# A change to a kernel

A Trainium2 kernel in raw Bass. Each change is traced through the code before it is run; then its result is given, and at the end why.

## The inputs

From the reference program:

~~~python
kernel_name = 'mk_gnn_resnorm_d2_gnn_r32_3bb84b'
~~~

The reference program's inputs, by name, type and shape:

~~~text
x: float32 [256, 768]
src: int32 [4096]
dst: int32 [4096]
L0_gnn_W1: float32 [768, 6144]
L0_gnn_a_src1: float32 [8, 768]
L0_gnn_a_dst1: float32 [8, 768]
L0_gnn_b1: float32 [6144]
L0_gnn_W2: float32 [6144, 768]
L0_gnn_a_src2: float32 [1, 768]
L0_gnn_a_dst2: float32 [1, 768]
L0_gnn_b2: float32 [768]
L1_gnn_W1: float32 [768, 1024]
L1_gnn_a_src1: float32 [4, 256]
L1_gnn_a_dst1: float32 [4, 256]
L1_gnn_b1: float32 [1024]
L1_gnn_g1: float32 [1024]
L1_gnn_be1: float32 [1024]
L1_gnn_Wr1: float32 [768, 1024]
L1_gnn_br1: float32 [1024]
L1_gnn_W2: float32 [1024, 768]
L1_gnn_a_src2: float32 [1, 768]
L1_gnn_a_dst2: float32 [1, 768]
L1_gnn_b2: float32 [768]
L1_gnn_g2: float32 [768]
L1_gnn_be2: float32 [768]
L1_gnn_Wr2: float32 [1024, 768]
L1_gnn_br2: float32 [768]
~~~

## The kernel

This version passes the check below. Parts that the changes do not touch are left out, as marked.

~~~python
from contextlib import ExitStack
import concourse.bass as bass
from concourse import mybir
ALU = mybir.AluOpType
ACT = mybir.ActivationFunctionType
F32 = mybir.dt.float32
F32R = mybir.dt.float32r
BF16 = mybir.dt.bfloat16
I32 = mybir.dt.int32
P = 128
N = 256
NT = N // P
D = 768
KD = D // P
H0 = 8
H1, C1 = 4, 256
HC = H1 * C1
KH = HC // P
E = 4096
ET = E // P
BANK = 512
SLOPE = 0.2
EPS = 1e-5
FAR = -1.0e30
CH = KD
# ... lines 26 to 30 left out
A_CONV2, A_GAT1A, A_GAT1B, A_GAT2 = H0, H0 + 1, H0 + 2, H0 + 3
HH = H1 // 2
HW = HH * C1
def block1_plan():
# ... lines 35 to 39 left out
    def group(what, part, k, width, who, slots, used):
# ... lines 41 to 45 left out
        for m, (slot, need) in enumerate(zip(slots, used)):
# ... lines 47 to 50 left out
            plan.append(dict(what=what, part=part, k=k + m, width=width, raw_group=g, raw_at=m * width,
                             first=m == 0, chunks=len(slots), free=free, full=16 * loads[g],
# ... lines 53 to 68 left out
    for i in range(0, 2 * KH, 2):
        slots, needs = [], []
        for j in (i, i + 1):
            slot = (j + 4) % CH
            slots.append(slot)
            if j < CH:
                lo, hi = D * slot // HW, (D * (slot + 1) - 1) // HW
# ... lines 76 to 81 left out
def build_gnn(nc, x, src, dst, b0_W1, b0_as1, b0_ad1, b0_b1, b0_W2, b0_as2, b0_ad2, b0_b2,
# ... lines 83 to 87 left out
    with ctx:
        def sb(name, shape, dt=F32):
            return ctx.enter_context(nc.sbuf_tensor(name, shape, dt))
        def sem(name):
            return ctx.enter_context(nc.semaphore(name))
        x_sb = sb("x_sb", [P, NT, D])
        xT_hi = sb("xT_hi", [P, KD, N], F32R)
        xT_lo = sb("xT_lo", [P, KD, N], F32R)
        counts = sb("counts", [P, NT, N])
        far = sb("far", [P, NT, N])
# ... lines 98 to 106 left out
        hs = sb("hs", [P, NT * HC])
        h_hi = sb("h_hi", [P, NT * HC], F32R)
        h_lo = sb("h_lo", [P, NT * HC], F32R)
# ... lines 110 to 112 left out
        zT_lo = sb("zT_lo", [P, KH, N], F32R)
        z = sb("z", [P, KH * N])
# ... lines 115 to 121 stand in the diff
        PAIRS = NT * H1
        a_s = sb("a_s", [P, PAIRS])
        a_d = sb("a_d", [P, PAIRS])
        a_d2 = sb("a_d2", [P, PAIRS])
# ... lines 126 to 131 stand in the diff
        rz = sb("rz", [P, PAIRS])
        stats = sb("stats", [P, NT, 2, 6])
# ... lines 134 to 148 left out
        ps = ctx.enter_context(nc.psum_tensor("ps", [P, 8 * BANK], F32))
        PROJ, ACC = 0, 3 * BANK
        S_AT, T_AT = 6 * BANK, 7 * BANK
        NAT_AT = [0, 6 * BANK]
        X1T_AT = [3 * BANK, 5 * BANK]
# ... lines 154 to 159 stand in the diff
        chunk_used = sem("chunk_used")
        first_loaded = sem("first_loaded")
# ... lines 162 to 166 left out
        att_loaded = sem("att_loaded")
# ... lines 168 to 179 left out
        far_done = sem("far_done")
        b1_ps = sem("b1_ps")
# ... lines 182 to 187 stand in the diff
        a_dst_done = sem("a_dst_done")
        scores_bc = sem("scores_bc")
        masked = sem("masked")
        top_done = sem("top_done")
        m_done = sem("m_done")
        bias_done = sem("bias_done")
        exps_done = sem("exps_done")
        emax_done = sem("emax_done")
        p_done = sem("p_done")
        rz_done = sem("rz_done")
        norm_done = sem("norm_done")
# ... lines 199 to 201 left out
        wt_ps = sem("wt_ps")
        wt_hi_done = sem("wt_hi_done")
# ... lines 204 to 210 stand in the diff
        nat_done = sem("nat_done")
        biased = sem("biased")
# ... lines 213 to 243 left out
        def slot_hi(c):
            return ring_hi[:, c * D:(c + 1) * D]
        def slot_lo(c):
            return ring_lo[:, c * D:(c + 1) * D]
        def raw_chunk(c):
            return raw[:, c // 2, (c % 2) * D:(c % 2 + 1) * D]
        def split_hi(eng, p, c, reused=True):
            if p is FIRST_PHASE and c == 0:
                eng.wait_ge(first_loaded, 16)
            elif c % 2 == 0 or p is FIRST_PHASE and c == 1:
                eng.wait_ge(raw_full[c // 2], 16 * p + 16)
            if reused:
                eng.wait_ge(chunk_used, CH * p + c - CH + 1)
            eng.activation(slot_hi(c), raw_chunk(c), ACT.Copy).then_inc(hi_done, 1)
# ... lines 258 to 263 left out
        def split_lo(eng, p, c):
            eng.wait_ge(hi_done, CH * p + c + 1)
            eng.tensor_tensor(slot_lo(c), raw_chunk(c), slot_hi(c).bitcast(F32), ALU.subtract)\
               .then_inc(lo_count(p, c)[0], 1)
        def split_hi1(eng, q):
            if q["first"]:
                eng.wait_ge(raw_full[q["raw_group"]], q["full"])
            eng.wait_ge(chunk_used, q["used"])
# ... lines 272 to 284 left out
        def heads_of(a):
            return HH if is_gat1(a) else 1
        def first_head(a):
            return HH * (a - A_GAT1A) if is_gat1(a) else 0
        def feat(t, a, i):
            if is_gat1(a):
                at = i * HC + (a - A_GAT1A) * HW
                return t[:, at:at + HW]
            return t[:, i * D:(i + 1) * D]
# ... lines 294 to 297 left out
        def source_at(a, i):
            if is_gat1(a):
                at = i * HC + (a - A_GAT1A) * HW
                return ps[:, at:at + HW]
            at = (ACC if isinstance(a, int) and a in (0, A_CONV2) else PROJ) + i * D
            return ps[:, at:at + D]
        def pT_at(a, k):
            return (2 - 2 * k + a - A_GAT1A) * BANK if is_gat1(a) else T_AT
# ... lines 306 to 318 stand in the diff
            return (t[:, k0:k1, i * P:(i + 1) * P],
                    ps[:, at:at + (k1 - k0) * P].rearrange("p (k n) -> p k n", n=P))
        def shift(i):
            at = NT * N + i * D
            return am[:].rearrange("p a b c -> p (a b c)")[:, at:at + D]
# ... lines 324 to 331 left out
        def scaled_late(a):
            return isinstance(a, int) and a >= A_CONV2
# ... lines 334 to 398 left out
        def _(pool):
# ... lines 400 to 408 left out
            def features_lo(a, tiles=range(NT)):
                for i in tiles:
                    pool.wait_ge(h_hi_done, 2 * a + i + 1)
                    pool.tensor_tensor(feat(h_lo, a, i), summed(a, i), feat(h_hi, a, i).bitcast(F32),
                                       ALU.subtract).then_inc(h_lo_done, 1)
            def phase_lo(p):
                for c in range(POOL_CH):
# ... lines 416 to 425 stand in the diff
                pool.tensor_tensor(x_sb[:, i, :], x_sb[:, i, :], rows_d[:, 3, :], ALU.add).then_inc(xb_done, 1)
            with pool.Fori(1, H0) as h:
# ... lines 428 to 463 left out
            pool.wait_ge(rows_loaded, 16 * 8)
            pool.tensor_tensor(rows_d[:, 2, :], rows_d[:, 2, :], rows_d[:, 3, :], ALU.add).then_inc(be_added, 1)
# ... lines 466 to 472 stand in the diff
                split_lo1(pool, q)
            features_lo(A_GAT2, tiles=(0,))
            for q in narrow[8:10]:
                split_lo1(pool, q)
            features_lo(A_GAT2, tiles=(1,))
# ... lines 478 to 483 left out
            pool.tensor_tensor(y1, y1, rows_d[:, 1, :], ALU.mult).then_inc(scaled, 1)
# ... lines 485 to 487 left out
        def _(act):
            def load_att(n, a_src, a_dst, width, reused=True):
                if reused:
                    act.wait_ge(a_dst_done, 2 * n)
                for half_at, v in ((0, a_src), (1, a_dst)):
                    act.dma_start(att[:, half_at * width:(half_at + 1) * width], v.partition_broadcast(P))\
                       .then_inc(att_loaded, 16)
# ... lines 495 to 502 left out
            for b in range(3):
                act.wait_ge(xT_ps, b + 1)
                act.activation(xT_hi[:, 2 * b:2 * b + 2, :].rearrange("p k n -> p (k n)"),
                               ps[:, (5 + b) * BANK:(6 + b) * BANK], ACT.Copy).then_inc(xT_hi_done, 1)
# ... lines 507 to 511 left out
            def features_copy(a, chunks, tile0=None, tiles=range(NT)):
                for i in tiles:
                    if i == 0 and tile0 is not None:
                        act.wait_ge(tile0_done, tile0)
# ... lines 516 to 527 stand in the diff
                act.activation(to, t, ACT.Identity, bias=offset[:, i:i + 1], scale=rstd[:, i:i + 1])\
                   .then_inc(act_normed, 1)
            y = [z[:, i * D:(i + 1) * D] for i in range(NT)]
            def exps(a):
                act.wait_ge(bias_done, 2 * a + 2)
                for k in range(first_head(a), first_head(a) + heads_of(a)):
                    for i in range(NT):
                        c = 2 * k + i
                        act.activation(e1[:, k, i, :], am[:, k, i, :], ACT.Exp, bias=bias1[:, c:c + 1])\
# ... lines 537 to 542 stand in the diff
                    at = pT_at(a, k)
                    act.activation(pT_hi[:, first_head(a) + k, :, :].rearrange("p j n -> p (j n)"),
                                   ps[:, at:at + 2 * N], ACT.Copy).then_inc(pT_hi_done, 1)
            def weights_tiles_hi(a):
# ... lines 547 to 611 stand in the diff
            head(H0 - 1, last=True)
            act.wait_ge(xb_done, NT)
            act.dma_start(rows_d[:, 3, :], b1_br2.partition_broadcast(P)).then_inc(rows_loaded, 16)
            def chunks_hi(first, end):
                for q in plan[first:end]:
# ... lines 617 to 627 left out
            for i in range(NT):
                for part in range(2):
                    act.wait_ge(x1T_ps, 2 * i + part + 1)
                    act.activation(*x1T_part(xT_hi, i, part), ACT.Copy).then_inc(x1T_hi_done, 1)
# ... lines 632 to 644 left out
            act.wait_ge(a_dst_done, before(A_GAT2))
            for half_at, v in ((0, b1_as2), (1, b1_ad2)):
                act.dma_start(att[:, half_at * D:(half_at + 1) * D], v[0:1, :].partition_broadcast(P))\
                   .then_inc(att_loaded, 16)
# ... lines 649 to 652 left out
            def h1_hi(half_at, i):
                act.wait_ge(h1T_ps, NT * half_at + i + 1)
                act.activation(*h1T_part(zT_hi, half_at, i), ACT.Copy).then_inc(h1T_hi_done, 1)
# ... lines 656 to 674 left out
        def _(pe):
            def pieces(i):
                return ((0, BANK, 0), (BANK, D, BANK)) if i == 0 else ((0, N, D), (N, D, 2 * BANK))
            def product(at, i, lhs_hi, lhs_lo, w_hi, w_lo, start, stop, bank2_wait=None, piece=None):
                last = None
                for n, (a, b) in enumerate(three(lhs_hi, lhs_lo, w_hi, w_lo)):
                    for lo, hi, to in pieces(i) if piece is None else pieces(i)[piece:piece + 1]:
                        if to == 2 * BANK and n == 0 and bank2_wait is not None:
                            pe.wait_ge(*bank2_wait)
                        last = pe.matmul(ps[:, at + to:at + to + hi - lo], a, b[:, lo:hi],
                                         start=start and n == 0 and to != D,
                                         stop=stop and n == PASSES - 1, skip_group_check=True)
                return last
            def chunk(p, c):
                pe.wait_ge(*lo_count(p, c))
            def node_tile(t, k, i):
                return t[:, k, i * P:(i + 1) * P]
            def keep_warm(times, at):
                for _ in range(times):
                    pe.matmul(ps[:, at:at + BANK], zeros[:, 0:P], zeros[:, :], start=True, stop=True)
# ... lines 695 to 703 stand in the diff
                    pe.wait_ge(z_lo_done, 3 * h + c // 2 + 1)
                chunk(p, c)
                for i in range(NT):
                    last = product(ACC, i, node_tile(zT_hi, c, i), node_tile(zT_lo, c, i),
                                   slot_hi(c), slot_lo(c), False, False)
                last.then_inc(chunk_used, 1)
            def scores(a):
                pe.wait_ge(a_src_done, before(a) + 2 * heads_of(a))
# ... lines 712 to 715 left out
                last.then_inc(scores_bc, 1)
            def weights(a):
                for k in range(heads_of(a)):
                    if scaled_late(a):
                        pe.wait_ge(p_done, before(a) + 2 * (k + 1))
                    else:
                        pe.wait_ge(norm_done, before(a) + 2 * (k + 1))
# ... lines 723 to 729 left out
            def weights_tiles(a):
                for i in range(NT):
                    pe.wait_ge(p_done, before(a) + i + 1)
                    for j in range(NT):
                        last = pe.transpose(ps[:, WT_AT[i] + j * P:WT_AT[i] + (j + 1) * P],
# ... lines 735 to 745 stand in the diff
                        for j in range(NT):
                            f = [feat(t, 0, j)[:, ch:ch + P] for t in (h_hi, h_lo)]
                            for n, (a, b) in enumerate(three(*f, pT_hi[:, 0, j, :], pT_lo[:, 0, j, :])):
                                last = pe.matmul(ps[:, at:at + N], a, b,
                                                 start=c == 0 and j == 0 and n == 0,
# ... lines 751 to 757 stand in the diff
                        w = [t[:, 0, j, i * P:(i + 1) * P] for t in (pT_hi, pT_lo)]
                        for n, (l, r) in enumerate(three(*w, feat(h_hi, a, j), feat(h_lo, a, j))):
                            for lo, hi in ((0, BANK), (BANK, D)):
                                last = pe.matmul(ps[:, NAT_AT[i] + lo:NAT_AT[i] + hi], l, r[:, lo:hi],
# ... lines 762 to 780 left out
            def count_edges():
                for i in range(NT):
                    for t in range(ET):
                        if i == 0 and t % per_home == 0:
                            pe.wait_ge(hot_done, 2 * (t + per_home))
                        last = pe.matmul(ps[:, (6 + i) * BANK:(6 + i) * BANK + N], hot(t, 1)[:, i * P:(i + 1) * P],
                                         hot(t, 0), start=t == 0, stop=t == ET - 1)
# ... lines 788 to 794 stand in the diff
                    pe.wait_ge(counts_copied, 2)
# ... lines 796 to 810 stand in the diff
                    accumulate(2 * h, h - 1, c)
                aggregate_T(h)
            rest_of_head(1)
            with pe.Fori(2, H0) as h:
# ... lines 815 to 820 left out
            for c in range(CH):
                if c % 2 == 0:
                    pe.wait_ge(z_lo_done, 3 * (H0 - 1) + c // 2 + 1)
                chunk(PHASES - 1, c)
                last = last_accumulate(c, 0)
# ... lines 826 to 835 stand in the diff
            keep_warm(15, idle)
            weights_tiles(A_CONV2)
            keep_warm(3, idle)
            aggregate(A_CONV2)
# ... lines 840 to 853 left out
            def wide_product(q, at, tiles=range(NT)):
# ... lines 855 to 862 left out
                if NT - 1 in tiles:
                    last.then_inc(chunk_used, 1)
# ... lines 865 to 872 left out
            for i in range(NT):
                for q in w1a:
# ... lines 875 to 878 left out
                    wide_product(q, 0, tiles=(i,))
            for q in w1b:
                if q["k"] == 1:
# ... lines 882 to 888 stand in the diff
                        for j in range(NT):
                            f = [feat(t, a, j)[:, k * C1:(k + 1) * C1] for t in (h_hi, h_lo)]
                            w = [t[:, first_head(a) + k, j, i * P:(i + 1) * P] for t in (pT_hi, pT_lo)]
                            for n, (l, r) in enumerate(three(*w, *f)):
# ... lines 893 to 902 left out
            def transpose_h1(half_at, i):
                pe.wait_ge(h1_done, NT * half_at + i + 1)
# ... lines 905 to 926 left out
            for q in w2[:H1_PART]:
                if q["k"] == 2:
                    transpose_h1(1, 0)
                narrow_product(q, 0, 1).then_inc(chunk_used, 1)
# ... lines 931 to 934 left out
                last = narrow_product(q, 0, 0)
            last.then_inc(tile0_done, 1)
# ... lines 937 to 943 stand in the diff
                if q["k"] == 1:
                    scores(A_GAT2)
# ... lines 946 to 949 left out
                last.then_inc(chunk_used, 1)
# ... lines 951 to 958 left out
            for q in wr2[H1_PART:]:
                narrow_product(q, 3 * BANK, 1, piece=0).then_inc(chunk_used, 1)
        @block.vector
        def _(dve):
            def input_lo(b):
                dve.wait_ge(xT_hi_done, b + 1)
                dve.tensor_tensor(xT_lo[:, 2 * b:2 * b + 2, :].rearrange("p k n -> p (k n)"),
                                  ps[:, (5 + b) * BANK:(6 + b) * BANK],
                                  xT_hi[:, 2 * b:2 * b + 2, :].rearrange("p k n -> p (k n)").bitcast(F32),
                                  ALU.subtract).then_inc(xT_lo_done, 1)
# ... lines 969 to 972 left out
            input_lo(1)
            input_lo(2)
# ... lines 975 to 981 stand in the diff
                    dve.tensor_scalar(hot(t, which), iota[:, :], edges_f[:, which, t:t + 1], None,
                                      ALU.is_equal).then_inc(hot_done, 1)
                if t == per_home - 1:
                    for c in range(POOL_CH, CH):
                        split_lo(dve, FIRST_PHASE, c)
            def dots(a, t, half_at, done, tiles=range(NT)):
                n = heads_of(a)
# ... lines 989 to 1002 stand in the diff
                   .then_inc(b2_added, 1)
            def both_dots(a, between=()):
                pairs = a + 1 if not isinstance(a, int) or a < A_GAT1B else a
                dve.wait_ge(att_loaded, 32 * pairs)
# ... lines 1007 to 1013 stand in the diff
                        for q in between if i == 0 else ():
                            split_lo1(dve, q)
                else:
                    dots(a, a_s, 0, a_src_done)
                    dots(a, a_d, 1, a_dst_done)
            def maxima(a):
                upto = before(a) + 2 * heads_of(a)
                first = first_head(a)
                small = slice(2 * first, 2 * (first + heads_of(a)))
                dve.wait_ge(a_dst_done, upto)
                dve.wait_ge(scores_bc, a + 1)
                dve.tensor_scalar(a_d2[:, small], a_d[:, small], SLOPE, None, ALU.mult)
                for k in range(heads_of(a)):
                    for i in range(NT):
                        c = 2 * (first + k) + i
                        dve.tensor_tensor_reduce(am[:, first + k, i, :], ps[:, s_at(a, k):s_at(a, k) + N],
                                                 far[:, i, :], 1.0, -3.0e38, ALU.add, ALU.max, mx[:, c:c + 1])\
# ... lines 1031 to 1048 stand in the diff
                        greater(g, k, i)
                    for i in range(NT):
# ... lines 1051 to 1066 stand in the diff
                dve.reciprocal(rz[:, small], zsum[:, small]).then_inc(rz_done, 1)
            def weights_lo(a):
                for k in range(heads_of(a)):
# ... lines 1070 to 1072 left out
                    dve.tensor_tensor(pT_lo[:, g, :, :].rearrange("p j n -> p (j n)"), ps[:, at:at + 2 * N],
                                      pT_hi[:, g, :, :].rearrange("p j n -> p (j n)").bitcast(F32),
                                      ALU.subtract).then_inc(pT_lo_done, 1)
            def weights_tiles_lo(a):
                for i in range(NT):
                    dve.wait_ge(wt_hi_done, tiles_before(a) + i + 1)
                    to, transposed = weights_tile(pT_lo, i)
                    dve.tensor_tensor(to, transposed, weights_tile(pT_hi, i)[0].bitcast(F32), ALU.subtract)\
# ... lines 1081 to 1104 stand in the diff
            both_dots(0)
            for i in range(NT):
                dve.wait_ge(counted, i + 1)
                dve.tensor_copy(counts[:, i, :], ps[:, (6 + i) * BANK:(6 + i) * BANK + N]).then_inc(counts_copied, 1)
            dve.wait_ge(counts_copied, NT)
            for i in range(NT):
                loops = counts[:, i, i * P:(i + 1) * P]
                dve.tensor_tensor(loops, loops, ident[:, :], ALU.add).then_inc(counts_done, 1)
# ... lines 1113 to 1138 stand in the diff
            def layer_mean(n, i, parts):
                dve.wait_ge(stats_done, parts)
# ... lines 1141 to 1148 left out
                else:
                    dve.tensor_scalar(ve[:, i:i + 1], mv[:, i, 1:2], EPS, None, ALU.add).then_inc(ve_done, 1)
# ... lines 1151 to 1163 left out
            dve.wait_ge(rz_done, A_CONV2 + 1)
# ... lines 1165 to 1169 left out
            for i in range(NT):
                dve.wait_ge(nat_done, i + 1)
                dve.scalar_tensor_tensor(y[i], ps[:, NAT_AT[i]:NAT_AT[i] + D], rz[:, i:i + 1], x_sb[:, i, :],
                                         ALU.mult, ALU.add).then_inc(biased, 1)
# ... lines 1174 to 1183 left out
            x1_lo(1, 1)
            def columns(half_at):
# ... lines 1186 to 1192 stand in the diff
                                      rows_hc[:, 3, columns(half_at)], ALU.add).then_inc(r_added, 1)
            both_dots(A_GAT1A, between=mine[3:6])
            maxima(A_GAT1A)
            normalise(A_GAT1A)
# ... lines 1197 to 1204 left out
            def biased_half(half_at, i):
                a = A_GAT1A + half_at
                dve.wait_ge(nat_done, 2 * NT + i + 1 - NT * (1 - half_at))
                for k in range(first_head(a), first_head(a) + HH):
                    dve.scalar_tensor_tensor(y1[i][:, k * C1:(k + 1) * C1],
                                             ps[:, i * HC + k * C1:i * HC + (k + 1) * C1],
                                             rz[:, 2 * k + i:2 * k + i + 1], rows_hc[:, 0, k * C1:(k + 1) * C1],
                                             ALU.mult, ALU.add).then_inc(biased, 1)
                dve.wait_ge(biased, NT + HH * (NT * half_at + i + 1))
                dve.bn_stats(stats[:, i, half_at, :], y1[i][:, columns(half_at)]).then_inc(stats_done, 1)
            dve.wait_ge(rz_done, A_GAT1A + 1)
# ... lines 1216 to 1219 left out
            dve.wait_ge(rz_done, A_GAT1B + 1)
            def h1_half(half_at, i):
                cols, n = columns(half_at), NT * half_at + i + 1
                t = y1[i][:, cols]
                dve.scalar_tensor_tensor(t, t, mv[:, i, 0:1], rows_hc[:, 1, cols],
                                         ALU.subtract, ALU.mult).then_inc(norm1, 1)
                dve.wait_ge(norm1, n)
                dve.wait_ge(rstd_done, NT + i + 1)
                dve.scalar_tensor_tensor(t, t, rstd[:, i:i + 1], rows_hc[:, 2, cols],
                                         ALU.mult, ALU.add).then_inc(norm2, 1)
                dve.wait_ge(norm2, n)
                dve.wait_ge(r_added, NT * half_at + i + 1)
                at = i * HC + half_at * HW
                dve.scalar_tensor_tensor(t, t, 0.0, hs[:, at:at + HW], ALU.max, ALU.add).then_inc(h1_done, 1)
            def h1_lo(half_at, i):
                dve.wait_ge(h1T_hi_done, NT * half_at + i + 1)
# ... lines 1236 to 1259 left out
            dve.wait_ge(rz_done, A_GAT2 + 1)
            dve.tensor_tensor(rz2[:, :], rz[:, 0:NT], rz[:, 0:NT], ALU.mult).then_inc(rz2_done, 1)
# ... lines 1262 to 1268 left out
            for i in range(NT):
# ... lines 1270 to 1277 left out
                else:
                    dve.wait_ge(scaled, 1)
                    dve.tensor_tensor(y[i], y[i], shift(i), ALU.add).then_inc(norm2, 1)
                dve.wait_ge(norm2, 2 * NT + i + 1)
                parts = (slice(0, D),) if i == 0 else (slice(N, D), slice(0, N))
                for n, cols in enumerate(parts):
# ... lines 1284 to 1287 left out
                    else:
                        dve.wait_ge(chunk_used, plan[-1]["n"] + 1)
# ... lines 1290 to 1300 left out
            for cols in OUT_HALVES:
                dve.tensor_scalar(x_sb[:, 1, cols], y[1][:, cols], mv[:, 1, 0:1], rstd[:, 1:2],
                                  ALU.subtract, ALU.mult).then_inc(out_ready, 1)
# ... lines 1304 to 1321 left out
~~~

## The check

Each version is built for the chip and then run in the instruction-level simulator with its race detector on. The run must end, and the outputs must be finite and agree with the reference within bounds. A version can fail by a data race, a semaphore race, a deadlock, NaN or inf, wrong values, a read of memory that it has not written, or a refusal by the build. The simulator fills memory that was never written with NaN and refuses most reads of bytes that still belong to an earlier tile. The race detector takes semaphore waits and drains, with what follows from them, as order. Queue order serves between TensorE's matmuls and transposes, except in the row-tile case below; on another engine it does not order a compute instruction's write after an earlier compute instruction's read, whatever the distance. It also counts as data races, when nothing orders them, two engines on one PSUM bank and 32-partition quadrant, reads included; two matmuls from different row tiles of one tiling mode into one bank and quadrant; and two Pool instructions in which different Q7 cores both read or both write the same 16 partitions, the cores being counted from each operand's start partition. A wait on an engine's compute instruction covers its earlier compute instructions. Most reads of SBUF or PSUM bytes last written under another tensor's name are refused, padding included.

## Change 1, to the kernel above

~~~diff
--- before.py
+++ after.py
@@ -115,7 +115,8 @@
         am = sb("am", [P, H1, NT, N])
         e1 = sb("e1", [P, H1, NT, N])
         e2 = sb("e2", [P, H1, NT, N])
-        b1_cols = sb("b1_cols", [P, H0 * KD])
+        b1_plus = sb("b1_plus", [P, H0 * KD])
+        b1_minus = sb("b1_minus", [P, H0 * KD])
         b1_rows = sb("b1_rows", [H0 * KD, P])
         rows_hc = sb("rows_hc", [P, 4, HC])
         rows_d = sb("rows_d", [P, 4, D])
@@ -126,6 +127,8 @@
         mx = sb("mx", [P, PAIRS])
         zc = sb("zc", [P, PAIRS])
         mm = sb("mm", [P, PAIRS])
+        cap1 = sb("cap1", [P, NT])
+        cap2 = sb("cap2", [P, NT])
         bias1 = sb("bias1", [P, PAIRS])
         bias2 = sb("bias2", [P, PAIRS])
         zsum = sb("zsum", [P, PAIRS])
@@ -154,6 +157,8 @@
         X1T_PARTS = [4, KD]
         H1_PART = KH // 2
         ELU_AT = [2 * BANK, 6 * BANK, 7 * BANK]
+        AM_AT = [T_AT, S_AT + N]
+        TOP_AT = T_AT + N
         raw_full = [sem(f"raw_full{g}") for g in range(RG)]
         hi_done = sem("hi_done")
         lo_by = {"pool": sem("lo_pool"), "dve": sem("lo_dve")}
@@ -182,6 +187,11 @@
         b1_ready = sem("b1_ready")
         xb_done = sem("xb_done")
         hs_done = sem("hs_done")
+        h_lo0_done = sem("h_lo0_done")
+        cap_done = sem("cap_done")
+        e_done = sem("e_done")
+        e_max_done = sem("e_max_done")
+        elu_relu = sem("elu_relu")
         h_hi_done = sem("h_hi_done")
         h_lo_done = sem("h_lo_done")
         a_src_done = sem("a_src_done")
@@ -204,7 +214,6 @@
         wt_lo_done = sem("wt_lo_done")
         agg_done = sem("agg_done")
         elu_exp = sem("elu_exp")
-        elu_neg = sem("elu_neg")
         z_done = sem("z_done")
         z_hi_done = sem("z_hi_done")
         z_lo_done = sem("z_lo_done")
@@ -306,13 +315,23 @@
         def s_at(a, k):
             return (a - A_GAT1A) * BANK + k * N if is_gat1(a) else S_AT
         def elu_at(h, q):
-            if isinstance(h, int) and h == 0:
-                return ELU_AT[(q + 1) % 3]
+            if isinstance(h, int) and h == 0 and q == 0:
+                return ACC
             return ELU_AT[q]
         def heads_before(a):
             return a if not isinstance(a, int) or a <= A_GAT1A else a + min(a - A_GAT1A, 2) * (HH - 1)
         def before(a):
             return 2 * heads_before(a)
+        def in_block0(a):
+            return not isinstance(a, int) or a < H0
+        def projected(h):
+            return CH if isinstance(h, int) and h == 0 else 2 * CH * h
+        def late(a):
+            return a - H0
+        def before_late(a):
+            return before(a) - 2 * H0
+        def am_at(i):
+            return ps[:, AM_AT[i]:AM_AT[i] + N]
         def x1T_part(t, i, part):
             k0, k1 = 0 if part == 0 else X1T_PARTS[0], X1T_PARTS[part]
             at = X1T_AT[i] + k0 * P
@@ -416,10 +435,8 @@
                     split_lo(pool, p, c)
             def head(h):
                 phase_lo(2 * h)
-                features_lo(h)
                 phase_lo(2 * h + 1)
             phase_lo(1)
-            features_lo(0)
             pool.wait_ge(b2_loaded, 16)
             pool.wait_ge(xT_ps, 3)
             for i in range(NT):
@@ -466,7 +483,7 @@
             pool.wait_ge(be_added, 1)
             pool.wait_ge(x1_done, 1)
             pool.wait_ge(act_normed, 1)
-            pool.wait_ge(exps_done, 2 * before(A_GAT2))
+            pool.wait_ge(exps_done, 2 * before_late(A_GAT2))
             for i in range(NT):
                 pool.tensor_tensor(shift(i), x_sb[:, i, :], rows_d[:, 2, :], ALU.add).then_inc(shifted, 1)
             for q in narrow[6:8]:
@@ -516,12 +533,16 @@
                     elif i == 0 or tile0 is not None:
                         act.wait_ge(chunk_used, chunks)
                     act.activation(feat(hs, a, i), source_at(a, i), ACT.Copy).then_inc(hs_done, 1)
+            def projected_hi(h):
+                act.wait_ge(a_dst_done, 2 * h + 2)
+                for i in range(NT):
+                    act.activation(feat(h_hi, h, i), source_at(h, i), ACT.Copy).then_inc(h_hi_done, 1)
             def features_hi(a, tiles=range(NT)):
                 for i in tiles:
                     if isinstance(a, int) and a == A_GAT2:
                         act.wait_ge(b2_added, i + 1)
                     else:
-                        act.wait_ge(hs_done, 2 * a + i + 1)
+                        act.wait_ge(hs_done, 2 * late(a) + i + 1)
                     act.activation(feat(h_hi, a, i), summed(a, i), ACT.Copy).then_inc(h_hi_done, 1)
             def layer_norm(n, i, to, t):
                 act.wait_ge(offset_done, ON_ACT.index((n, i)) + 1)
@@ -537,6 +558,12 @@
                            .then_inc(exps_done, 1)
                         act.activation(e2[:, k, i, :], am[:, k, i, :], ACT.Exp, bias=bias2[:, c:c + 1],
                                        scale=SLOPE).then_inc(exps_done, 1)
+            def exps0(h):
+                act.wait_ge(bias_done, 2 * h + 2)
+                for i in (1, 0):
+                    act.activation(e1[:, 0, i, :], am_at(i), ACT.Exp, bias=bias1[:, i:i + 1]).then_inc(e_done, 1)
+                    act.activation(am_at(i), am_at(i), ACT.Exp, bias=bias2[:, i:i + 1], scale=SLOPE)\
+                       .then_inc(e_done, 1)
             def weights_hi(a):
                 for k in range(heads_of(a)):
                     act.wait_ge(pT_ps, pT_before(a) + k + 1)
@@ -547,65 +574,57 @@
                 for i in range(NT):
                     act.wait_ge(wt_ps, tiles_before(a) + i + 1)
                     act.activation(*weights_tile(pT_hi, i), ACT.Copy).then_inc(wt_hi_done, 1)
-            def elu(h, first=False):
+            def elu(h):
                 for q in range(3):
                     act.wait_ge(agg_done, 3 * h + q + 1)
-                    if not first:
-                        act.wait_ge(z_lo_done, 3 * h + q - 2)
                     for c in range(2):
                         t = 2 * q + c
                         at = elu_at(h, q) + c * N
-                        act.activation(z[:, t * N:(t + 1) * N], ps[:, at:at + N], ACT.Exp,
-                                       bias=b1_cols[:, bass.ds(KD * h + t, 1)]).then_inc(elu_exp, 1)
+                        act.activation(z[:, t * N:(t + 1) * N], ps[:, at:at + N], ACT.Relu,
+                                       bias=b1_minus[:, bass.ds(KD * h + t, 1)], scale=-1.0).then_inc(elu_relu, 1)
                     if q >= 1:
                         elu_hi(h, q - 1)
+                    act.wait_ge(elu_relu, 6 * h + 2 * q + 2)
+                    pair = z[:, 2 * q * N:(2 * q + 2) * N]
+                    act.activation(pair, pair, ACT.Exp, scale=-1.0).then_inc(elu_exp, 1)
                 elu_hi(h, 2)
             def elu_hi(h, q):
                 act.wait_ge(z_done, 6 * h + 2 * q + 2)
+                at = elu_at(h, q)
                 act.activation(zT_hi[:, 2 * q:2 * q + 2, :].rearrange("p k n -> p (k n)"),
-                               z[:, 2 * q * N:(2 * q + 2) * N], ACT.Copy).then_inc(z_hi_done, 1)
+                               ps[:, at:at + 2 * N], ACT.Copy, bias=-1.0).then_inc(z_hi_done, 1)
             def att_for(h, last=False):
                 if last:
                     load_att(h, b0_as2[0:1, :], b0_ad2[0:1, :], D)
                 else:
                     load_att(h, att_row(b0_as1, h), att_row(b0_ad1, h), D)
             def softmax_and_elu(h, last=False):
-                for c in (0, 1):
-                    split_hi(act, 2 * h + 1, c)
+                projected_hi(h)
+                exps0(h)
                 att_for(h + 1, last)
-                exps(h)
-                for c in (2, 3):
+                for c in range(4):
                     split_hi(act, 2 * h + 1, c)
                 weights_hi(h)
                 for c in (4, 5):
                     split_hi(act, 2 * h + 1, c)
                 elu(h)
             def head(h, last=False):
-                for c in range(CH - 1):
+                for c in range(CH):
                     split_hi(act, 2 * h, c)
-                features_copy(h, 2 * CH * h)
-                split_hi(act, 2 * h, CH - 1)
-                features_hi(h)
                 softmax_and_elu(h, last)
-            for c in range(4):
+            for c in range(CH):
                 split_hi(act, 1, c)
-            features_copy(0, CH)
-            for c in (4, 5):
-                split_hi(act, 1, c)
-            features_hi(0)
+            projected_hi(0)
             att_for(1)
             for c in (0, 1, 2):
                 split_hi(act, 2, c)
-            exps(0)
+            exps0(0)
             split_hi(act, 2, 3)
             weights_hi(0)
-            act.wait_ge(h_lo_done, 2)
-            features_copy(1, 2 * CH)
-            act.wait_ge(b1_ready, 1)
-            elu(0, first=True)
+            act.wait_ge(b1_ready, 2)
+            elu(0)
             split_hi(act, 2, 4)
             split_hi(act, 2, 5)
-            features_hi(1)
             softmax_and_elu(1)
             with act.Fori(2, H0 - 1) as h:
                 head(h)
@@ -695,9 +714,11 @@
             def project_chunk(p, h, c, loop=False, at=PROJ):
                 chunk(p, c)
                 for i in range(NT):
-                    wait = (z_done, 6 * h - 4) if c == 0 and i == 1 and loop else None
-                    last = product(at, i, node_tile(xT_hi, c, i), node_tile(xT_lo, c, i),
-                                   slot_hi(c), slot_lo(c), c == 0, c == CH - 1, wait)
+                    by_piece = c == 0 and i == 1 and loop
+                    for piece in (0, 1) if by_piece else (None,):
+                        wait = (z_lo_done, 3 * h - 2) if by_piece else None
+                        last = product(at, i, node_tile(xT_hi, c, i), node_tile(xT_lo, c, i),
+                                       slot_hi(c), slot_lo(c), c == 0, c == CH - 1, wait, piece=piece)
                 last.then_inc(chunk_used, 1)
             def accumulate(p, h, c):
                 if c % 2 == 0:
@@ -735,11 +756,9 @@
                                             e2[:, 0, i, j * P:(j + 1) * P], ident[:, :])
                     last.then_inc(wt_ps, 1)
             def aggregate_T(h):
-                pe.wait_ge(h_lo_done, 2 * h + 2)
+                pe.wait_ge(h_lo0_done, 2 * h + 2)
                 pe.wait_ge(pT_lo_done, h + 1)
                 for q in range(3):
-                    if elu_at(h, q) == ELU_AT[0] and isinstance(h, int) and h == 0:
-                        pe.wait_ge(hs_done, 4)
                     for c in range(2):
                         ch = (2 * q + c) * P
                         at = elu_at(h, q) + c * N
@@ -751,7 +770,7 @@
                                                  stop=j == NT - 1 and n == PASSES - 1, skip_group_check=True)
                     last.then_inc(agg_done, 1)
             def aggregate(a):
-                pe.wait_ge(h_lo_done, 2 * a + 2)
+                pe.wait_ge(h_lo_done, 2 * late(a) + 2)
                 for i in range(NT):
                     pe.wait_ge(wt_lo_done, tiles_before(a) + i + 1)
                     for j in range(NT):
@@ -788,7 +807,7 @@
                     last.then_inc(counted, 1)
             for c in range(CH):
                 if c == 0:
-                    pe.wait_ge(b1_ready, 1)
+                    pe.wait_ge(b1_ready, 2)
                 if c == 2:
                     count_edges()
                 if c == 3:
@@ -796,15 +815,19 @@
                     scores(0)
                 project_chunk(1, 1, c)
             weights(0)
-            pe.wait_ge(hs_done, NT)
-            for b in range(3):
+            def clear_acc(b):
                 pe.matmul(ps[:, ACC + b * BANK:ACC + (b + 1) * BANK], zeros[:, 0:P], zeros[:, :],
                           start=True, stop=False, skip_group_check=True)
+            pe.wait_ge(h_lo0_done, NT)
+            clear_acc(1)
+            clear_acc(2)
             aggregate_T(0)
+            pe.wait_ge(z_lo_done, 1)
+            clear_acc(0)
             def rest_of_head(h):
                 for c in range(CH):
-                    if c == 2:
-                        pe.wait_ge(z_done, 6 * h)
+                    if c == 1:
+                        pe.wait_ge(z_lo_done, 3 * h)
                         scores(h)
                     if c == 5:
                         weights(h)
@@ -826,10 +849,10 @@
             last.then_inc(tile0_done, 1)
             for c in range(CH):
                 last_accumulate(c, 1, piece=1)
-            pe.wait_ge(hs_done, 2 * A_CONV2 + 1)
+            pe.wait_ge(hs_done, 2 * late(A_CONV2) + 1)
             for c in range(CH):
                 last_accumulate(c, 1, piece=0).then_inc(chunk_used, 1)
-            pe.wait_ge(z_done, 6 * H0)
+            pe.wait_ge(z_lo_done, 3 * H0)
             idle = PROJ
             keep_warm(8, idle)
             scores(A_CONV2)
@@ -882,7 +905,7 @@
                     scores(A_GAT1A)
                 wide_product(q, 0)
             def aggregate_half(a):
-                pe.wait_ge(h_lo_done, 2 * a + 2)
+                pe.wait_ge(h_lo_done, 2 * late(a) + 2)
                 pe.wait_ge(pT_lo_done, pT_before(a) + HH)
                 for i in range(NT):
                     for k in range(HH):
@@ -937,7 +960,7 @@
             pe.wait_ge(h1T_lo_done, 4)
             for q in w2[H1_PART:]:
                 narrow_product(q, 0, 1, piece=1)
-            pe.wait_ge(hs_done, 2 * A_GAT2 + 1)
+            pe.wait_ge(hs_done, 2 * late(A_GAT2) + 1)
             for q in w2[H1_PART:]:
                 narrow_product(q, 0, 1, piece=0).then_inc(chunk_used, 1)
             for q in wr2[:H1_PART]:
@@ -975,7 +998,8 @@
             dve.wait_ge(edges_loaded, 32)
             dve.tensor_copy(edges_f[:, :, :], edges[:, :, :]).then_inc(edges_cast, 1)
             dve.wait_ge(b1_ps, 1)
-            dve.tensor_copy(b1_cols[:, :], ps[:, BANK:BANK + H0 * KD]).then_inc(b1_ready, 1)
+            dve.tensor_scalar(b1_plus[:, :], ps[:, BANK:BANK + H0 * KD], 1.0, None, ALU.add).then_inc(b1_ready, 1)
+            dve.tensor_scalar(b1_minus[:, :], ps[:, BANK:BANK + H0 * KD], -1.0, None, ALU.mult).then_inc(b1_ready, 1)
             dve.wait_ge(edges_cast, 2)
             for t in range(ET):
                 for which in range(2):
@@ -989,14 +1013,18 @@
                 w, row = (C1, HC) if n > 1 else (D, D)
                 junk = (e1, e2)[half_at][:].rearrange("p a b c -> p (a b c)")
                 for i in tiles:
-                    if half_at == 0:
-                        dve.wait_ge(hs_done, 2 * a + i + 1)
+                    if half_at == 0 and in_block0(a):
+                        dve.wait_ge(chunk_used, projected(a))
+                    elif half_at == 0:
+                        dve.wait_ge(hs_done, 2 * late(a) + i + 1)
+                    of = source_at(a, i) if in_block0(a) else feat(hs, a, i)
                     for k in range(first_head(a), first_head(a) + n):
                         at = (k * NT + i) * w if n > 1 else i * D
                         dve.tensor_tensor_reduce(junk[:, at:at + w],
-                                                 feat(hs, a, i)[:, (k - first_head(a)) * w:(k - first_head(a) + 1) * w],
+                                                 of[:, (k - first_head(a)) * w:(k - first_head(a) + 1) * w],
                                                  att[:, half_at * row + k * w:half_at * row + (k + 1) * w],
-                                                 1.0, 0.0, ALU.mult, ALU.add, t[:, 2 * k + i:2 * k + i + 1])\
+                                                 1.0 - SLOPE if in_block0(a) and half_at else 1.0, 0.0,
+                                                 ALU.mult, ALU.add, t[:, 2 * k + i:2 * k + i + 1])\
                            .then_inc(done, 1)
             def add_b2(i):
                 dve.tensor_tensor(summed(A_GAT2, i), feat(hs, A_GAT2, i), rows_d[:, 0, :], ALU.add)\
@@ -1007,7 +1035,7 @@
                 if isinstance(a, int) and a in (A_CONV2, A_GAT1A, A_GAT2):
                     for i in range(NT):
                         if a == A_GAT2 and i == 0:
-                            dve.wait_ge(hs_done, 2 * a + 1)
+                            dve.wait_ge(hs_done, 2 * late(a) + 1)
                             add_b2(0)
                         dots(a, a_s, 0, a_src_done, tiles=(i,))
                         dots(a, a_d, 1, a_dst_done, tiles=(i,))
@@ -1031,18 +1059,18 @@
                            .then_inc(masked, 1)
                 dve.wait_ge(masked, upto)
                 dve.tensor_tensor(zc[:, small], mx[:, small], a_d[:, small], ALU.add).then_inc(top_done, 1)
-                dve.wait_ge(top_done, a + 1)
+                dve.wait_ge(top_done, late(a) + 1)
                 dve.scalar_tensor_tensor(mm[:, small], zc[:, small], SLOPE, zc[:, small], ALU.mult, ALU.max)\
                    .then_inc(m_done, 1)
-                dve.wait_ge(m_done, a + 1)
+                dve.wait_ge(m_done, late(a) + 1)
                 dve.tensor_tensor(bias1[:, small], a_d[:, small], mm[:, small], ALU.subtract).then_inc(bias_done, 1)
                 dve.tensor_tensor(bias2[:, small], a_d2[:, small], mm[:, small], ALU.subtract).then_inc(bias_done, 1)
             def normalise(a):
                 def greater(g, k, i):
-                    dve.wait_ge(exps_done, 2 * before(a) + 4 * k + 2 * (i + 1))
+                    dve.wait_ge(exps_done, 2 * before_late(a) + 4 * k + 2 * (i + 1))
                     dve.tensor_tensor(e1[:, g, i, :], e1[:, g, i, :], e2[:, g, i, :], ALU.max)\
                        .then_inc(emax_done, 1)
-                by_tile = scaled_late(a) and heads_of(a) == 1
+                by_tile = heads_of(a) == 1
                 for k in range(heads_of(a)):
                     g = first_head(a) + k
                     for i in () if by_tile else range(NT):
@@ -1051,16 +1079,47 @@
                         c = 2 * g + i
                         if by_tile:
                             greater(g, k, i)
-                        dve.wait_ge(emax_done, before(a) + 2 * k + i + 1)
+                        dve.wait_ge(emax_done, before_late(a) + 2 * k + i + 1)
                         dve.scalar_tensor_tensor(e2[:, g, i, :], e1[:, g, i, :], 1.0, counts[:, i, :], ALU.mult,
                                                  ALU.mult, accum_out=zsum[:, c:c + 1]).then_inc(p_done, 1)
-                if scaled_late(a):
-                    return
-                inverse_sums(a)
-                dve.wait_ge(rz_done, a + 1)
+            def dots0(h):
+                dve.wait_ge(att_loaded, 32 * (h + 1))
+                dots(h, a_s, 0, a_src_done)
+                dots(h, a_d, 1, a_dst_done, tiles=(0,))
+                dve.wait_ge(scores_bc, h + 1)
+                dots(h, a_d, 1, a_dst_done, tiles=(1,))
+            def masked_maxima(h):
                 for i in range(NT):
-                    dve.tensor_scalar(am[:, 0, i, :], e2[:, 0, i, :], rz[:, i:i + 1], None,
-                                      ALU.mult).then_inc(norm_done, 1)
+                    dve.tensor_tensor_reduce(am_at(i), ps[:, S_AT:S_AT + N], far[:, i, :], 1.0, -3.0e38,
+                                             ALU.add, ALU.max, ps[:, TOP_AT + i:TOP_AT + i + 1]).then_inc(masked, 1)
+                dve.wait_ge(masked, 2 * h + 2)
+                dve.wait_ge(a_dst_done, 2 * h + 2)
+                top = ps[:, TOP_AT:TOP_AT + NT]
+                d = a_d[:, 0:NT]
+                dve.scalar_tensor_tensor(cap1[:, :], top, -SLOPE, d, ALU.mult, ALU.add).then_inc(cap_done, 1)
+                dve.scalar_tensor_tensor(cap2[:, :], top, -1.0, d, ALU.mult, ALU.subtract).then_inc(cap_done, 1)
+                dve.wait_ge(cap_done, 2 * h + 2)
+                dve.scalar_tensor_tensor(bias1[:, 0:NT], top, -1.0, cap1[:, :], ALU.mult, ALU.min)\
+                   .then_inc(bias_done, 1)
+                dve.scalar_tensor_tensor(bias2[:, 0:NT], top, -SLOPE, cap2[:, :], ALU.mult, ALU.min)\
+                   .then_inc(bias_done, 1)
+            def projected_lo(h):
+                for i in range(NT):
+                    dve.wait_ge(h_hi_done, 2 * h + i + 1)
+                    dve.tensor_tensor(feat(h_lo, h, i), source_at(h, i), feat(h_hi, h, i).bitcast(F32),
+                                      ALU.subtract).then_inc(h_lo0_done, 1)
+            def normalised(h):
+                for n, i in enumerate((1, 0)):
+                    dve.wait_ge(e_done, 4 * h + 2 * n + 2)
+                    dve.tensor_tensor(am_at(i), am_at(i), e1[:, 0, i, :], ALU.max).then_inc(e_max_done, 1)
+                    dve.wait_ge(e_max_done, 2 * h + n + 1)
+                    dve.scalar_tensor_tensor(am_at(i), am_at(i), 1.0, counts[:, i, :], ALU.mult, ALU.mult,
+                                             accum_out=zsum[:, i:i + 1]).then_inc(p_done, 1)
+                inverse_sums(h)
+                dve.wait_ge(rz_done, h + 1)
+                for i in range(NT):
+                    dve.tensor_scalar(am[:, 0, i, :], am_at(i), rz[:, i:i + 1], None, ALU.mult)\
+                       .then_inc(norm_done, 1)
             def inverse_sums(a):
                 dve.wait_ge(p_done, before(a) + 2 * heads_of(a))
                 small = slice(2 * first_head(a), 2 * (first_head(a) + heads_of(a)))
@@ -1081,24 +1140,22 @@
                        .then_inc(wt_lo_done, 1)
             def elu(h):
                 for q in range(3):
-                    pair = z[:, 2 * q * N:(2 * q + 2) * N]
-                    dve.wait_ge(elu_exp, 6 * h + 2 * q + 2)
-                    dve.tensor_scalar(pair, pair, 1.0, -1.0, ALU.min, ALU.add).then_inc(elu_neg, 1)
-                    dve.wait_ge(elu_neg, 3 * h + q + 1)
+                    dve.wait_ge(elu_exp, 3 * h + q + 1)
                     for c in range(2):
                         t = 2 * q + c
-                        dve.scalar_tensor_tensor(z[:, t * N:(t + 1) * N],
-                                                 ps[:, elu_at(h, q) + c * N:elu_at(h, q) + (c + 1) * N],
-                                                 b1_cols[:, bass.ds(KD * h + t, 1)], z[:, t * N:(t + 1) * N],
+                        at = elu_at(h, q) + c * N
+                        dve.scalar_tensor_tensor(ps[:, at:at + N], ps[:, at:at + N],
+                                                 b1_plus[:, bass.ds(KD * h + t, 1)], z[:, t * N:(t + 1) * N],
                                                  ALU.add, ALU.max).then_inc(z_done, 1)
                     if q >= 1:
                         elu_lo(h, q - 1)
                 elu_lo(h, 2)
             def elu_lo(h, q):
                 dve.wait_ge(z_hi_done, 3 * h + q + 1)
+                at = elu_at(h, q)
                 hi = zT_hi[:, 2 * q:2 * q + 2, :].rearrange("p k n -> p (k n)")
-                dve.tensor_tensor(zT_lo[:, 2 * q:2 * q + 2, :].rearrange("p k n -> p (k n)"),
-                                  z[:, 2 * q * N:(2 * q + 2) * N], hi.bitcast(F32), ALU.subtract)\
+                dve.scalar_tensor_tensor(zT_lo[:, 2 * q:2 * q + 2, :].rearrange("p k n -> p (k n)"),
+                                         ps[:, at:at + 2 * N], -1.0, hi.bitcast(F32), ALU.add, ALU.subtract)\
                    .then_inc(z_lo_done, 1)
             for c in range(POOL_CH, CH):
                 split_lo(dve, 1, c)
@@ -1113,26 +1170,25 @@
             dve.wait_ge(counts_done, NT)
             dve.tensor_scalar(far[:, :, :], counts[:, :, :], 0.0, FAR, ALU.is_equal, ALU.mult).then_inc(far_done, 1)
             dve.wait_ge(far_done, 1)
-            def softmax_and_elu(h, phase=None, dotted=False):
-                if not dotted:
-                    both_dots(h)
-                maxima(h)
+            def softmax_and_elu(h, phase=None):
+                dots0(h)
+                masked_maxima(h)
                 if phase is not None:
                     split_lo(dve, phase, CH - 1)
-                normalise(h)
+                projected_lo(h)
+                normalised(h)
                 weights_lo(h)
                 for c in range(POOL_CH, CH):
                     split_lo(dve, 2 * h + 1, c)
                 elu(h)
-            maxima(0)
-            normalise(0)
+            dve.wait_ge(scores_bc, 1)
+            masked_maxima(0)
+            projected_lo(0)
+            normalised(0)
             weights_lo(0)
-            dve.wait_ge(att_loaded, 32 * 2)
-            dots(1, a_s, 0, a_src_done)
             elu(0)
             split_lo(dve, 2, POOL_CH)
-            dots(1, a_d, 1, a_dst_done)
-            softmax_and_elu(1, phase=2, dotted=True)
+            softmax_and_elu(1, phase=2)
             with dve.Fori(2, H0) as h:
                 split_lo(dve, 2 * h, POOL_CH)
                 softmax_and_elu(h, phase=2 * h)
@@ -1186,7 +1242,7 @@
                 return slice(half_at * HW, (half_at + 1) * HW)
             def residual(half_at):
                 dve.wait_ge(chunk_used, plan[(3 + half_at) * KD - 1]["n"] + 1)
-                dve.wait_ge(h_lo_done, 2 * (A_GAT1A + half_at) + 2)
+                dve.wait_ge(h_lo_done, 2 * late(A_GAT1A + half_at) + 2)
                 for i in range(NT):
                     at = 4 * BANK + i * HC + half_at * HW
                     dve.tensor_tensor(hs[:, at - 4 * BANK:at - 4 * BANK + HW], ps[:, at:at + HW],
~~~

### Trace

1. Inventory, in diff order.
- Buffers: `b1_cols` becomes `b1_plus` and `b1_minus`; `cap1` and `cap2` are new.
- PSUM: `AM_AT` names bank 7 columns 0..255 and bank 6 columns 256..511; `TOP_AT` is bank 7 column 256.
- Semaphores: `h_lo0_done`, `cap_done`, `e_done`, `e_max_done`, `elu_relu` are added; `elu_neg` goes.
- Helpers: `elu_at(0, 0)` is now bank 3; `late`, `before_late`, `projected`, `am_at` are new.
- Pool: `features_lo` leaves block 0; the `exps_done` target is rebased.
- ACT: `projected_hi`, `exps0`, a new `elu`, and a new chunk order.
- PE: the bank 2 wait is by piece on `z_lo_done`; `aggregate_T` waits `h_lo0_done`; `clear_acc` is split; `scores` moves to c == 1; late waits are rebased.
- DVE: `dots` reads PSUM in block 0; `dots0`, `masked_maxima`, `projected_lo`, `normalised` and a new `elu` appear.

2. Bias tables. DVE writes both from bank 1 and raises `b1_ready` to 2. PE waits 2 before writing bank 1, and ACT waits 2 before `elu(0)`. DVE reads `b1_plus` after `elu_exp`, which follows ACT's wait. Both writes are ordered with their readers. Growth is 208 bytes per partition, so a space sum is skipped.

3. Rebased counts. `late(A_CONV2)` is 0, so `hs_done` targets start at 1, matching block 0's lost increments. For `A_GAT2`, `heads_before` is 11 + 2 = 13, `before` is 26 and `before_late` is 10. The Pool target is 20: 4 exponentials from conv2 and 16 from four heads. `masked`, `bias_done`, `p_done` and `rz_done` keep their rate per block 0 head; `top_done` and `m_done` start at 1. The printed counts agree.

4. Softmax algebra. With t the top and D = 0.8d, `cap1` = D - 0.2t and `bias1` = min(-t, D - 0.2t), which is d - m. `cap2` = -t - D and `bias2` = min(-0.2t, -t - D), which is 0.2d - m. Each instruction has only one tensor in PSUM. The values are right.

5. ELU. Relu(-x - b), then Exp with scale -1, gives exp(min(v, 0)). The max with v + 1 gives ELU + 1, and both hi and lo subtract 1. ACT waits `elu_relu` at 6h + 2q + 2 before its in-place Exp. DVE writes the bank after `elu_exp` 3h + q + 1, ACT reads it after `z_done`, and DVE reads it after `z_hi_done`. Could the next head's Relu overwrite `z` early? `elu_hi(h, 2)` has waited for `z_done` 6h + 6, so that write is ordered.

6. PE. For head 2, bank 2 waits `z_lo_done` 3·2 - 2 = 4, which is head 1's first pair; for head 7 it waits 19, head 6's first pair. The piece at D never starts; tile 0's start in bank 1 has cleared its bits, so it overwrites. `scores(1)` waits for 3, the end of head 0's use of banks 6 and 7. `clear_acc(0)` follows `z_lo_done` 1, after the last read of bank 3 by head 0's ELU. The loop call of `project_chunk` is left out, but its old wait of 6h - 4 fits h as the projected head.

7. Progress. ACT's `split_hi(2h, 5)` needs `chunk_used` 12h, the end of projection h. The DVE dots need that same count, and PE's `scores(h)` at c == 1 needs only those dots and `z_lo_done` 3h. `dots0` waits `scores_bc` after issuing tile 0 of `a_d`; PE needs only `a_src_done` for it. No cycle is visible.

8. Projection reads. Is the raw PSUM projection shared safely by ACT and DVE? `projected_hi(h)` waits for `a_dst_done` 2h + 2, then issues tile 0 and tile 1. `projected_lo(h)` for i = 0 runs `dve.wait_ge(h_hi_done, 2 * h + i + 1)`, that is 2h + 1, which covers ACT's tile 0 only. Take h = 0 at ACC = 1536. Tile 0 is 1536..2303: bank 3 and the lower half of bank 4. Tile 1 is 2304..3071: the upper half of bank 4 and bank 5. So DVE may read bank 4 for tile 0 while ACT reads bank 4 for tile 1, in the same quadrants.

9. Does anything else order those two? DVE's preceding waits in `masked_maxima` are on its own counters and `scores_bc`. ACT's tile 1 copy waits on nothing later than `a_dst_done` 2. Neither waits for the other. The page on PSUM says that two engines on one bank and quadrant collide even when both read and the columns are disjoint. For h = 1 the same happens in bank 1: 512..767 against 768..1023; middle head 4 and last head 7 repeat it. This is a bank race.

10. `exps0`. The first `act.activation(e1[:, 0, i, :], am_at(i), ...)` reads `am_at(i)`. The next activation writes `am_at(i)` with no wait between them. Its `e_done` increment is waited on only by DVE. ACT queue order does not put a write after an earlier read under this check, so for i = 1 and again for i = 0 this is a second unordered pair. The new ELU has a wait for its own in-place step; this place has none.

11. Neighbours in banks 6 and 7. DVE's first `normalised` pass uses bank 6 after `e_done` 4h + 2, while ACT is on bank 7. The transposes into bank 7 wait for `norm_done` 2h + 2, after the last `am_at` and top reads. These accesses are separated.

12. Weighing. Algebra, counts and progress hold on the printed lines. Two ordering faults remain: the bank shared by the two projection tiles, and the ACT overwrite of `am_at` after an unguarded read. Both are present from head 0, before any output is compared. The forecast is a data race, the shared bank 4 or the `am_at` overwrite being reported first.

Verdict before the run: it fails with a data race (chance of passing: 8 in 100).

### Result

The version failed with a data race.

~~~text
PsumBankConflict: PSUM bank conflict (core 0): DVE READ(ps) and the earlier Activation READ(ps) both use PSUM bank 4, partitions 0-31, and nothing orders them: the earlier instruction is Activation instruction #24 and engine DVE is only synchronized with Activation instructions through #23.
Prior Instruction I-427 : ACT Activation out=[dt.float32r@h_hi_set+768:[[2048, 128], [1, 768]]] in=[dt.float32@ps_set+2304:[[4096, 128], [1, 768]], 0, 1, 0] func=ActivationFunctionType.Copy  update:S[h_hi_done]++1
Current Instruction I-2500 : DVE TensorTensor wait:S[h_hi_done]>=1 out=[dt.float32r@h_lo_set:[[2048, 128], [1, 768]]] in=[dt.float32@ps_set+1536:[[4096, 128], [1, 768]], dt.float32@h_hi_set:[[2048, 128], [1, 768]]] op=AluOpType.subtract  update:S[h_lo0_done]++1
~~~

## Trying a fix

Steps 8 and 9 found this: #24 is the copy of tile 1 from ps+2304, while the DVE subtraction at ps+1536 waits only for `h_hi_done` 1, instruction #23, and both read bank 4. Step 10's unordered overwrite of `am_at(i)` in `exps0` is mended as well.

~~~diff
--- before.py
+++ after.py
@@ -561,6 +561,7 @@
             def exps0(h):
                 act.wait_ge(bias_done, 2 * h + 2)
-                for i in (1, 0):
+                for n, i in enumerate((1, 0)):
                     act.activation(e1[:, 0, i, :], am_at(i), ACT.Exp, bias=bias1[:, i:i + 1]).then_inc(e_done, 1)
+                    act.wait_ge(e_done, 4 * h + 2 * n + 1)
                     act.activation(am_at(i), am_at(i), ACT.Exp, bias=bias2[:, i:i + 1], scale=SLOPE)\
                        .then_inc(e_done, 1)
@@ -1106,5 +1107,5 @@
             def projected_lo(h):
                 for i in range(NT):
-                    dve.wait_ge(h_hi_done, 2 * h + i + 1)
+                    dve.wait_ge(h_hi_done, 2 * h + NT)
                     dve.tensor_tensor(feat(h_lo, h, i), source_at(h, i), feat(h_hi, h, i).bitcast(F32),
                                       ALU.subtract).then_inc(h_lo0_done, 1)
~~~

DVE now starts on the projection only after both ACT copies of that head, so the shared banks 4 and 1 are read by one engine at a time. ACT gives both copies without needing `h_lo0_done`, so no cycle arises. The `e_done` targets 4h + 1 and 4h + 3 match four increments per head, and each orders the overwrite after its read. No buffer is added. What remains is a hidden fault in lines left out or in later heads. Chance of passing: 80 in 100.

The patched version passed the check.

The pass confirms that the race is cured; it was not run on a chip. The need of the `e_done` wait is not proven. The forecast's "DVE now starts on the projection only after both ACT copies" is false: `dots` reads it before the copies, and only `projected_lo` follows them. Given up is the overlap of tile 0's subtraction with tile 1's copy.

## Why change 1 failed

The deciding rule is in the message and the Trainium skill's PSUM page: two engines on one bank and quadrant collide, even when both read disjoint columns. Before the change the features were copied from PSUM to `hs`, and DVE's `dots` read that copy in SBUF, so no wait per tile had to separate ACT and DVE inside a bank here.

On a chip the page measured wrong read data and error 1004 where such reads overlap. Here ACT starts in bank 4 while DVE has 512 columns of bank 3 to read first. The page rates suggest they may miss each other in time, but nothing guarantees it. Not run on a chip.

The trace in hindsight. Steps 8 and 9 decided it, and the reported pair is theirs. Step 9 misplaces one wait: `masked_maxima` has no wait on `scores_bc`. That wait stands ahead of the call, before `masked_maxima(0)` and inside `dots0` for later heads. The conclusion is unchanged.

Step 10's "a second unordered pair" follows from the check's rule as printed, but no message reports it. The patched version adds a wait there together with the bank repair, so its pass does not show that the check would have refused the overwrite. Step 12's "Two ordering faults remain" is therefore confirmed for one.

Step 6 partly rested on the left-out loop call of `project_chunk`.

To carry over. When two engines begin to share a PSUM region tile by tile, map each tile to banks: if a tile boundary falls inside a bank, a per-tile wait alone does not order the neighbouring tile's access to that bank in the same 32-partition quadrants, reads included.
